# A change to a kernel

A Trainium2 kernel in Tile for eight cores. Each change is traced through the code before it is run; then its result is given, and at the end why.

## The inputs

From the reference program:

~~~python
kernel_name = 'mk_conv_seq_d2_conv_nchw384_r4_2826e3'
~~~

The reference program's inputs, by name, type and shape, before any split over the cores:

~~~text
x: bfloat16 [16, 96, 56, 56]
L0_conv_dw_w: bfloat16 [96, 1, 7, 7]
L0_conv_dw_b: bfloat16 [96]
L0_conv_ln_w: bfloat16 [96]
L0_conv_ln_b: bfloat16 [96]
L0_conv_w1: bfloat16 [96, 384]
L0_conv_b1: bfloat16 [384]
L0_conv_grn_gamma: bfloat16 [384]
L0_conv_grn_beta: bfloat16 [384]
L0_conv_w2: bfloat16 [384, 96]
L0_conv_b2: bfloat16 [96]
L1_conv_weight: bfloat16 [96, 1, 3, 3]
L1_conv_bias: bfloat16 [96]
~~~

## The kernel

This version passes the check below. Lines that stand in the diff are not repeated here, as marked.

~~~python
import numpy as np
from concourse import bass, mybir
from concourse.libnrt import PhysicalAddress, get_dma_mask_from_physical, logical_to_physical_core_id
BF = mybir.dt.bfloat16
F32 = mybir.dt.float32
# ... lines 6 to 28 stand in the diff
        nc.vector.tensor_tensor(out=t[:], in0=y[:], in1=y[:], op=ALU.mult)
        nc.vector.scalar_tensor_tensor(out=t[:], in0=t[:], scalar=-0.5, in1=v, op0=ALU.mult, op1=ALU.mult)
        nc.vector.scalar_tensor_tensor(out=y[:], in0=t[:], scalar=1.5, in1=y[:], op0=ALU.add, op1=ALU.mult)
    return y
def kernel(tc, ins, outs):
    nc = tc.nc
    x, out = ins["x"], outs[0]
    G = [list(range(8))]
    pid = nc.sync.partition_id()
    is0 = pid == 0
    def dap(name, off, dims):
# ... lines 40 to 181 stand in the diff
            nc.vector.scalar_tensor_tensor(out=var[:], in0=S[0:98, 64:96], scalar=1.0 / 96, in1=mu2[:], op0=ALU.mult, op1=ALU.subtract)
            nc.vector.tensor_scalar(out=var[:], in0=var[:], scalar1=0.0, scalar2=1e-6, op0=ALU.max, op1=ALU.add)
# ... lines 184 to 189 stand in the diff
            Rb = dp.tile([128, 392], BF, name=f"Rb{img}", tag="Rb", bufs=1)
            nc.scalar.copy(Rb[:], R[:, 0:392])
            yn = dp.tile([128, 6, 392], BF, name=f"yn{img}", tag="yn", bufs=1)
# ... lines 193 to 201 stand in the diff
                    tl = [ph.tile([128, 2, 512], F32, name=f"h{img}_{h}_{par}_{k}", tag="h") for k in range(2)]
                    for b in range(6):
                        for j in range(4):
                            nc.tensor.matmul(tl[j // 2][:, j % 2, 0:392], lhsT=W1p[32 * j:32 * j + 32, par, b, 128 * h:128 * h + 128], rhs=yn[32 * j:32 * j + 32, b, :], start=b == 0, stop=b == 5, tile_position=(32 * j, 0))
# ... lines 206 to 219 stand in the diff
            den = dp.tile([128, 1], F32, name=f"den{img}", tag="den", bufs=2)
# ... lines 221 to 287 stand in the diff
~~~

## The check

Each version is built for the chip and then run in the instruction-level simulator with its race detector on. The run must end, and the outputs must be finite and agree with the reference within bounds. A version can fail by a data race, a semaphore race, a deadlock, NaN or inf, wrong values, a read of memory that it has not written, or a refusal by the build. The simulator fills memory that was never written with NaN and refuses most reads of bytes that still belong to an earlier tile. Tile gives a tile its slot at its first write; tiles of one tag take their slots in the order in which the code first writes them, while other ready work may be reordered; a deadlock over slots is found when the kernel is built. The race detector takes semaphore waits and drains, with what follows from them, as order. Queue order serves between TensorE's matmuls and transposes, except in the row-tile case below; on another engine it does not order a compute instruction's write after an earlier compute instruction's read, whatever the distance. It also counts as data races, when nothing orders them, two engines on one PSUM bank and 32-partition quadrant, reads included; two matmuls from different row tiles of one tiling mode into one bank and quadrant; and two Pool instructions in which different Q7 cores both read or both write the same 16 partitions, the cores being counted from each operand's start partition. A wait on an engine's compute instruction covers its earlier compute instructions. Most reads of SBUF or PSUM bytes last written under another tensor's name are refused, padding included.

## Change 1, to the kernel above

~~~diff
--- before.py
+++ after.py
@@ -6,23 +6,28 @@
 I32 = mybir.dt.int32
 AF = mybir.ActivationFunctionType
 ALU = mybir.AluOpType
+ET = mybir.EngineType
 HW = 3136
+IMG = 96 * HW
 DELTA = 2.0 ** -17 * (1 - 2.0 ** -6)
 def input_shard_spec():
     return {"x": (("core_a", "core_b", "hbm"), None, None, None)}
 def _consts():
     p = np.arange(128)
-    m16 = (p[:, None] % 16 == np.arange(16)[None]).astype(np.float32)
-    m32 = (p[:, None] % 32 == np.arange(32)[None]).astype(np.float32)
-    ones8 = (p[:, None] // 16 == np.arange(8)[None]).astype(np.float32)
-    ident = np.eye(128, dtype=np.float32)
-    one = np.ones((128, 128), np.float32)
-    mpar = ((p[:, None] // 16) % 2 == np.arange(2)[None]).astype(np.float32)
-    return np.concatenate([m16, m32, ones8, ident, one, mpar], axis=1)
+    s = p // 16
+    m16 = p[:, None] % 16 == np.arange(16)[None]
+    m32 = p[:, None] % 32 == np.arange(32)[None]
+    ones8 = s[:, None] == np.arange(8)[None]
+    ident = np.eye(128)
+    one = np.ones((128, 96))
+    mpar = s[:, None] % 2 == np.arange(2)[None]
+    dym = np.stack([(s[:, None] - par) == np.arange(7)[None] for par in range(2)], 1).reshape(128, 14)
+    edge = np.stack([s >= 3, s >= 1, s <= 6, s <= 4], 1)
+    return np.concatenate([a.astype(np.float32) for a in (m16, m32, ones8, ident, one, mpar, dym, edge)], axis=1)
 def rsqrt(nc, pool, v, shape, iters, name):
     P, W = shape
-    y = pool.tile([P, W], F32, name=name + "_y", tag=name + "_y")
-    t = pool.tile([P, W], F32, name=name + "_t", tag=name + "_t")
+    y = pool.tile([P, W], F32, name=name + "_y", tag=f"ry{W}", bufs=2)
+    t = pool.tile([P, W], F32, name=name + "_t", tag=f"rt{W}", bufs=2)
     nc.vector.tensor_scalar(out=t[:].bitcast(I32), in0=v.bitcast(I32), scalar1=1, scalar2=None, op0=ALU.logical_shift_right)
     nc.vector.tensor_scalar(out=y[:].bitcast(I32), in0=t[:].bitcast(I32), scalar1=-1.0, scalar2=float(0x5F3759DF), op0=ALU.mult, op1=ALU.add)
     for _ in range(iters):
@@ -40,142 +45,186 @@
         h = ins[name]
         return bass.AP(h.tensor if hasattr(h, "tensor") else h, off, dims)
     with tc.sbuf_pool(name="w", bufs=1) as wp, tc.sbuf_pool(name="d", bufs=1) as dp, \
-            tc.psum_pool(name="ps", bufs=4) as pp, tc.psum_pool(name="ph", bufs=2) as ph:
-        CN = 16 + 32 + 8 + 128 + 128 + 2
-        cst = wp.tile([128, CN], BF, name="cst")
-        cdr = nc.inline_tensor(_consts())
+            tc.psum_pool(name="ps", bufs=4) as pp, tc.psum_pool(name="ph", bufs=2) as ph, \
+            tc.manual_schedule(engines={ET.PE, ET.Activation, ET.DVE, ET.SP}):
+        rcv = [[wp.tile([128, 8, 3, 392], BF, name=f"rcv{i}{h}") for h in range(2)] for i in range(2)]
+        C = _consts()
+        cst = wp.tile([128, C.shape[1]], BF, name="cst")
+        cdr = nc.inline_tensor(C)
         nc.gpsimd.dma_start(cst[:], cdr[:, :])
-        m16, m32, ones8 = cst[:, 0:16], cst[:, 16:48], cst[:, 48:56]
-        ident, onesb, mpar = cst[:, 56:184], cst[:, 184:312], cst[:, 312:314]
-        onesf = wp.tile([128, 128], F32, name="onesf")
-        nc.gpsimd.memset(onesf[:], 1.0)
-        mparf = wp.tile([128, 2], F32, name="mparf")
-        nc.vector.tensor_copy(mparf[:], mpar)
-        Wv = wp.tile([128, 6, 2, 7], BF, name="Wv")
-        nc.vector.memset(Wv[:], 0.0)
-        nc.sync.dma_start(out=Wv[0:16, :, 1, :], in_=dap("L0_conv_dw_w", 0, [[49, 16], [784, 6], [1, 7]]))
-        for s in range(1, 7):
-            nc.sync.dma_start(out=Wv[16 * s:16 * s + 16], in_=dap("L0_conv_dw_w", 7 * (s - 1), [[49, 16], [784, 6], [1, 14]]))
-        nc.sync.dma_start(out=Wv[112:128, :, 0, :], in_=dap("L0_conv_dw_w", 42, [[49, 16], [784, 6], [1, 7]]))
+        off = [0]
+        def cut(n):
+            off[0] += n
+            return cst[:, off[0] - n:off[0]]
+        m16, m32, ones8, ident, onesb, mpar = cut(16), cut(32), cut(8), cut(128), cut(96), cut(2)
+        dym, edge = cut(14), cut(4)
         X8 = {}
-        def load_x8(img):
-            for b in range(6):
-                t = dp.tile([128, 56, 56], BF, name=f"x8_{img}_{b}", tag="x8", bufs=6)
-                X8[img, b] = t
+        def load_x8(img, b, eng):
+            t = dp.tile([128, 56, 56], BF, name=f"x8_{img}_{b}", tag="x8", bufs=6)
+            X8[img, b] = t
+            base = img * IMG + 16 * b * HW
+            lo, hi = 0, 55
+            f = t[:].rearrange("p r w -> p (r w)")
+            if img == 0 and b == 0:
+                lo = 3
                 nc.gpsimd.memset(t[:, 0:3, :], 0.0)
-                nc.gpsimd.memset(t[:, 52:56, :], 0.0)
-                for s in range(8):
-                    lo, hi = max(0, 3 - s), min(56, 59 - s)
-                    nc.sync.dma_start(out=t[16 * s:16 * s + 16, lo:hi, :], in_=x[img, 16 * b:16 * b + 16, lo + s - 3:hi + s - 3, :])
-        load_x8(0)
-        def small(name, shape, dims):
+            if img == 1 and b == 5:
+                hi = 52
+                nc.gpsimd.memset(t[:, 52:55, :], 0.0)
+            eng.dma_start(out=f[:, 56 * lo:56 * hi], in_=dap("x", base + 56 * (lo - 3), [[56, 8], [HW, 16], [1, 56 * (hi - lo)]]))
+            if lo:
+                eng.dma_start(out=f[48:128, 0:168], in_=dap("x", base, [[56, 5], [HW, 16], [1, 168]]))
+                eng.dma_start(out=f[16:48, 112:168], in_=dap("x", base, [[56, 2], [HW, 16], [1, 56]]))
+            else:
+                nc.gpsimd.tensor_tensor(out=t[:, 0:4:2, :], in0=t[:, 0:4:2, :], in1=edge[:, 0:2].unsqueeze(2).to_broadcast([128, 2, 56]), op=ALU.mult)
+            if hi != 55:
+                eng.dma_start(out=f[0:80, 56 * 52:56 * 55], in_=dap("x", base + 49 * 56, [[56, 5], [HW, 16], [1, 168]]))
+                eng.dma_start(out=f[80:112, 56 * 52:56 * 53], in_=dap("x", base + 54 * 56, [[56, 2], [HW, 16], [1, 56]]))
+            else:
+                nc.gpsimd.tensor_tensor(out=t[:, 52:56:2, :], in0=t[:, 52:56:2, :], in1=edge[:, 2:4].unsqueeze(2).to_broadcast([128, 2, 56]), op=ALU.mult)
+        def small(name, shape, dims, eng):
             t = wp.tile(shape, BF, name=name + "_s")
-            nc.scalar.dma_start(out=t[:], in_=dap(name, 0, dims))
-            f = wp.tile(shape, F32, name=name + "_f")
+            eng.dma_start(out=t[:], in_=dap(name, 0, dims))
+            return t
+        def col(name, eng):
+            return small(name, [96, 1], [[1, 96], [1, 1]], eng)
+        def hid(name, eng):
+            return small(name, [128, 3], [[1, 128], [128, 3]], eng)
+        def f32(t, shape):
+            f = wp.tile(shape, F32, name=t.name + "_f" if hasattr(t, "name") else None)
             nc.vector.tensor_copy(f[:], t[:])
-            return t, f
-        dwbn, _ = small("L0_conv_dw_b", [96, 1], [[1, 96], [1, 1]])
-        _, lnw = small("L0_conv_ln_w", [96, 1], [[1, 96], [1, 1]])
-        lnb, _ = small("L0_conv_ln_b", [96, 1], [[1, 96], [1, 1]])
-        _, b1 = small("L0_conv_b1", [128, 3], [[1, 128], [128, 3]])
-        _, gam = small("L0_conv_grn_gamma", [128, 3], [[1, 128], [128, 3]])
-        bet, _ = small("L0_conv_grn_beta", [128, 3], [[1, 128], [128, 3]])
-        _, b2 = small("L0_conv_b2", [96, 1], [[1, 96], [1, 1]])
-        cbn, _ = small("L1_conv_bias", [96, 1], [[1, 96], [1, 1]])
-        _, cw = small("L1_conv_weight", [96, 9], [[9, 96], [1, 9]])
-        w1n = wp.tile([96, 384], BF, name="w1n")
-        nc.scalar.dma_start(out=w1n[:], in_=dap("L0_conv_w1", 0, [[384, 96], [1, 384]]))
-        w2n = wp.tile([128, 3, 96], BF, name="w2n")
-        nc.scalar.dma_start(out=w2n[:], in_=dap("L0_conv_w2", 0, [[96, 128], [96 * 128, 3], [1, 96]]))
+            return f
+        dwn = small("L0_conv_dw_w", [96, 7, 7], [[49, 96], [1, 49]], nc.scalar)
+        load_x8(0, 0, nc.sync)
+        load_x8(0, 1, nc.sync)
+        dwbn = col("L0_conv_dw_b", nc.scalar)
+        lnwn = col("L0_conv_ln_w", nc.scalar)
+        w1n = small("L0_conv_w1", [96, 384], [[384, 96], [1, 384]], nc.scalar)
+        for b in range(2, 6):
+            load_x8(0, b, nc.sync)
+        cbn = col("L1_conv_bias", nc.sync)
+        lnb = col("L0_conv_ln_b", nc.sync)
+        b1n = hid("L0_conv_b1", nc.sync)
+        gamn = hid("L0_conv_grn_gamma", nc.sync)
+        bet = hid("L0_conv_grn_beta", nc.sync)
+        b2n = col("L0_conv_b2", nc.sync)
+        cwn = small("L1_conv_weight", [96, 9], [[9, 96], [1, 9]], nc.sync)
+        w2n = small("L0_conv_w2", [128, 3, 96], [[96, 128], [96 * 128, 3], [1, 96]], nc.sync)
         Xn = wp.tile([96, 2, 56, 56], BF, name="Xn")
-        nc.scalar.dma_start(out=Xn[:], in_=x.rearrange("i c h w -> c i h w"))
-        Wc = wp.tile([128, 6, 7, 2, 16], BF, name="Wc")
-        for par in range(2):
-            src = Wv[:, :, 1 - par, :]
-            nc.vector.tensor_tensor(
-                out=Wc[:, :, :, par, :],
-                in0=src.unsqueeze(3).to_broadcast([128, 6, 7, 16]),
-                in1=m16.unsqueeze(1).unsqueeze(1).to_broadcast([128, 6, 7, 16]), op=ALU.mult)
         sel16 = dp.tile([96, 6, 8, 16], BF, name="sel16", tag="t", bufs=2)
         nc.vector.tensor_copy(sel16[:], ident[0:96, 0:96].rearrange("p (b c) -> p b c", b=6).unsqueeze(2).to_broadcast([96, 6, 8, 16]))
-        sel32 = dp.tile([96, 3, 4, 32], BF, name="sel32", tag="y2", bufs=2)
-        nc.vector.tensor_copy(sel32[:], ident[0:96, 0:96].rearrange("p (b c) -> p b c", b=3).unsqueeze(2).to_broadcast([96, 3, 4, 32]))
         def sel(t, b):
             return t[:, b].rearrange("p n k -> p (n k)")
+        wps = pp.tile([128, 512], F32, name="wps", tag="w")
+        for b in range(6):
+            nc.tensor.matmul(wps[:, 49 * b:49 * b + 49], lhsT=sel(sel16, b), rhs=dwn[:].rearrange("p a b -> p (a b)"), start=True, stop=True)
+        Wc = wp.tile([128, 6, 7, 2, 16], BF, name="Wc")
+        wv = wps[:, 0:294].rearrange("p (b y x) -> p b x y", b=6, y=7)
+        for lo, hi in ((0, 1), (1, 6)):
+            n = hi - lo
+            for par in range(2):
+                pr = dp.tile([128, 6, 7, 7], F32, name=f"pr{lo}{par}", tag="sq", bufs=1)
+                ws = dp.tile([128, 6, 7], F32, name=f"ws{lo}{par}", tag="ws", bufs=2)
+                nc.vector.tensor_tensor(out=pr[:, 0:n], in0=wv[:, lo:hi], in1=dym[:, 7 * par:7 * par + 7].unsqueeze(1).unsqueeze(1).to_broadcast([128, n, 7, 7]), op=ALU.mult)
+                nc.vector.tensor_reduce(out=ws[:, 0:n], in_=pr[:, 0:n], axis=mybir.AxisListType.X, op=ALU.add)
+                nc.vector.tensor_tensor(
+                    out=Wc[:, lo:hi, :, par, :],
+                    in0=ws[:, 0:n].unsqueeze(3).to_broadcast([128, n, 7, 16]),
+                    in1=m16.unsqueeze(1).unsqueeze(1).to_broadcast([128, n, 7, 16]), op=ALU.mult)
         vps = pp.tile([128, 512], F32, name="vps", tag="w")
         for b in range(6):
             nc.tensor.matmul(vps[:, b:b + 1], lhsT=sel(sel16, b), rhs=dwbn[:], start=True, stop=True)
-        for b in range(3):
-            nc.tensor.matmul(vps[:, 6 + b:7 + b], lhsT=sel(sel32, b), rhs=cbn[:], start=True, stop=True)
-        vecs = wp.tile([128, 9], F32, name="vecs")
-        nc.vector.tensor_copy(vecs[:], vps[:, 0:9])
-        dwb, cb = vecs[:, 0:6], vecs[:, 6:9]
-        w1s = dp.tile([96, 384], F32, name="w1s", tag="sq", bufs=1)
-        nc.vector.tensor_scalar(out=w1s[:], in0=w1n[:], scalar1=lnw[:, 0:1], scalar2=None, op0=ALU.mult)
-        w1sb = dp.tile([96, 384], BF, name="w1sb", tag="tt", bufs=2)
-        nc.vector.tensor_copy(w1sb[:], w1s[:])
-        cs = pp.tile([128, 512], F32, name="cs", tag="w")
-        nc.tensor.matmul(cs[0:96, 0:384], lhsT=onesb[0:96, 0:96], rhs=w1sb[:], start=True, stop=True)
-        w1c = dp.tile([96, 384], BF, name="w1c", tag="tt", bufs=2)
-        nc.vector.scalar_tensor_tensor(out=w1c[:], in0=cs[0:96, 0:384], scalar=-1.0 / 96, in1=w1s[:], op0=ALU.mult, op1=ALU.add)
+        dwb = wp.tile([128, 6], F32, name="dwb")
+        nc.vector.tensor_copy(dwb[:], vps[:, 0:6])
+        mparf = wp.tile([128, 2], F32, name="mparf")
+        nc.vector.tensor_copy(mparf[:], mpar)
         W1p = wp.tile([128, 2, 6, 384], BF, name="W1p")
-        for b in range(6):
-            wps = pp.tile([128, 512], F32, name=f"wps{b}", tag="w")
-            nc.tensor.matmul(wps[:, 0:384], lhsT=sel(sel16, b), rhs=w1c[:], start=True, stop=True)
-            nc.scalar.activation(W1p[:, 0, b, :], wps[:, 0:384], AF.Copy, scale=mparf[:, 0:1])
-            nc.vector.tensor_scalar(out=W1p[:, 1, b, :], in0=wps[:, 0:384], scalar1=mparf[:, 1:2], scalar2=None, op0=ALU.mult)
         b1p = wp.tile([128, 3], F32, name="b1p")
-        t1 = pp.tile([128, 512], F32, name="t1", tag="w")
-        for h in range(3):
-            nc.tensor.matmul(t1[:, h:h + 1], lhsT=w1n[:, 128 * h:128 * h + 128], rhs=lnb[:], start=True, stop=True)
-        nc.vector.tensor_tensor(out=b1p[:], in0=t1[:, 0:3], in1=b1[:], op=ALU.add)
-        b2p = wp.tile([96, 1], F32, name="b2p")
-        t2 = pp.tile([128, 512], F32, name="t2", tag="w")
-        for h in range(3):
-            nc.tensor.matmul(t2[0:96, 0:1], lhsT=w2n[:, h, :], rhs=bet[:, h:h + 1], start=h == 0, stop=h == 2)
-        nc.vector.scalar_tensor_tensor(out=b2p[:], in0=t2[0:96, 0:1], scalar=-DELTA, in1=b2[:], op0=ALU.add, op1=ALU.add)
-        ab = wp.tile([96, 9], F32, name="ab")
-        pw = wp.tile([96, 9], F32, name="pw")
-        gg = wp.tile([96, 9], F32, name="gg")
-        sg = wp.tile([96, 9], F32, name="sg")
-        nc.vector.tensor_scalar(out=ab[:].bitcast(I32), in0=cw[:].bitcast(I32), scalar1=0x7FFFFFFF, scalar2=None, op0=ALU.bitwise_and)
-        nc.vector.tensor_scalar(out=ab[:], in0=ab[:], scalar1=2.0 ** -14, scalar2=1.0, op0=ALU.max, op1=ALU.min)
-        nc.vector.tensor_scalar(out=pw[:].bitcast(I32), in0=ab[:].bitcast(I32), scalar1=0x7F800000, scalar2=None, op0=ALU.bitwise_and)
-        nc.vector.scalar_tensor_tensor(out=gg[:], in0=pw[:], scalar=2.0 ** 0.5, in1=ab[:], op0=ALU.mult, op1=ALU.is_lt)
-        nc.vector.scalar_tensor_tensor(out=pw[:], in0=gg[:], scalar=1.0, in1=pw[:], op0=ALU.add, op1=ALU.mult)
-        nc.vector.tensor_scalar(out=sg[:], in0=cw[:], scalar1=0.0, scalar2=None, op0=ALU.is_lt)
-        nc.vector.scalar_tensor_tensor(out=sg[:], in0=cw[:], scalar=0.0, in1=sg[:], op0=ALU.is_gt, op1=ALU.subtract)
-        nc.vector.tensor_tensor(out=pw[:], in0=pw[:], in1=sg[:], op=ALU.mult)
-        W2d = wp.tile([96, 9, 32], BF, name="W2d")
-        nc.vector.tensor_tensor(out=W2d[:], in0=pw[:].unsqueeze(2).to_broadcast([96, 9, 32]), in1=m32[0:96].unsqueeze(1).to_broadcast([96, 9, 32]), op=ALU.mult)
-        bq = wp.tile([128, 3], F32, name="bq")
-        nc.vector.tensor_scalar(out=bq[:], in0=cb, scalar1=-DELTA, scalar2=192.0, op0=ALU.add, op1=ALU.add)
-        nc.vector.tensor_scalar(out=bq[:], in0=bq[:], scalar1=-192.0, scalar2=-32768.0, op0=ALU.add, op1=ALU.max)
-        nc.vector.tensor_scalar(out=bq[:], in0=bq[:], scalar1=32767.0, scalar2=None, op0=ALU.min)
+        P = {}
+        def setup_w1():
+            lnw = f32(lnwn, [96, 1])
+            w1s = dp.tile([96, 384], F32, name="w1s", tag="sq", bufs=1)
+            nc.vector.tensor_scalar(out=w1s[:], in0=w1n[:], scalar1=lnw[:, 0:1], scalar2=None, op0=ALU.mult)
+            w1sb = dp.tile([96, 384], BF, name="w1sb", tag="tt", bufs=2)
+            nc.vector.tensor_copy(w1sb[:], w1s[:])
+            yield
+            cs = pp.tile([128, 512], F32, name="cs", tag="w")
+            nc.tensor.matmul(cs[0:96, 0:384], lhsT=onesb[0:96, 0:96], rhs=w1sb[:], start=True, stop=True)
+            w1c = dp.tile([96, 384], BF, name="w1c", tag="tt", bufs=2)
+            nc.vector.scalar_tensor_tensor(out=w1c[:], in0=cs[0:96, 0:384], scalar=-1.0 / 96, in1=w1s[:], op0=ALU.mult, op1=ALU.add)
+            yield
+            for b in range(6):
+                q = pp.tile([128, 512], F32, name=f"w1q{b}", tag="w")
+                nc.tensor.matmul(q[:, 0:384], lhsT=sel(sel16, b), rhs=w1c[:], start=True, stop=True)
+                nc.scalar.activation(W1p[:, 0, b, :], q[:, 0:384], AF.Copy, scale=mparf[:, 0:1])
+                nc.vector.tensor_scalar(out=W1p[:, 1, b, :], in0=q[:, 0:384], scalar1=mparf[:, 1:2], scalar2=None, op0=ALU.mult)
+                if b % 3 == 2:
+                    yield
+        def setup_rest():
+            b1 = f32(b1n, [128, 3])
+            gam = f32(gamn, [128, 3])
+            b2 = f32(b2n, [96, 1])
+            cw = f32(cwn, [96, 9])
+            sel32 = dp.tile([96, 3, 4, 32], BF, name="sel32", tag="y2", bufs=2)
+            nc.vector.tensor_copy(sel32[:], ident[0:96, 0:96].rearrange("p (b c) -> p b c", b=3).unsqueeze(2).to_broadcast([96, 3, 4, 32]))
+            q = pp.tile([128, 512], F32, name="q1", tag="w")
+            for h in range(3):
+                nc.tensor.matmul(q[:, h:h + 1], lhsT=w1n[:, 128 * h:128 * h + 128], rhs=lnb[:], start=True, stop=True)
+            for b in range(3):
+                nc.tensor.matmul(q[:, 3 + b:4 + b], lhsT=sel(sel32, b), rhs=cbn[:], start=True, stop=True)
+            for h in range(3):
+                nc.tensor.matmul(q[0:96, 6:7], lhsT=w2n[:, h, :], rhs=bet[:, h:h + 1], start=h == 0, stop=h == 2)
+            nc.vector.tensor_tensor(out=b1p[:], in0=q[:, 0:3], in1=b1[:], op=ALU.add)
+            b2p = wp.tile([96, 1], F32, name="b2p")
+            nc.vector.scalar_tensor_tensor(out=b2p[:], in0=q[0:96, 6:7], scalar=-DELTA, in1=b2[:], op0=ALU.add, op1=ALU.add)
+            bq = wp.tile([128, 3], F32, name="bq")
+            nc.vector.tensor_scalar(out=bq[:], in0=q[:, 3:6], scalar1=-DELTA, scalar2=192.0, op0=ALU.add, op1=ALU.add)
+            nc.vector.tensor_scalar(out=bq[:], in0=bq[:], scalar1=-192.0, scalar2=-32768.0, op0=ALU.add, op1=ALU.max)
+            nc.vector.tensor_scalar(out=bq[:], in0=bq[:], scalar1=32767.0, scalar2=None, op0=ALU.min)
+            ab, pw, gg, sg = (wp.tile([96, 9], F32, name=n) for n in ("ab", "pw", "gg", "sg"))
+            nc.vector.tensor_scalar(out=ab[:].bitcast(I32), in0=cw[:].bitcast(I32), scalar1=0x7FFFFFFF, scalar2=None, op0=ALU.bitwise_and)
+            nc.vector.tensor_scalar(out=ab[:], in0=ab[:], scalar1=2.0 ** -14, scalar2=1.0, op0=ALU.max, op1=ALU.min)
+            nc.vector.tensor_scalar(out=pw[:].bitcast(I32), in0=ab[:].bitcast(I32), scalar1=0x7F800000, scalar2=None, op0=ALU.bitwise_and)
+            nc.vector.scalar_tensor_tensor(out=gg[:], in0=pw[:], scalar=2.0 ** 0.5, in1=ab[:], op0=ALU.mult, op1=ALU.is_lt)
+            nc.vector.scalar_tensor_tensor(out=pw[:], in0=gg[:], scalar=1.0, in1=pw[:], op0=ALU.add, op1=ALU.mult)
+            nc.vector.tensor_scalar(out=sg[:], in0=cw[:], scalar1=0.0, scalar2=None, op0=ALU.is_lt)
+            nc.vector.scalar_tensor_tensor(out=sg[:], in0=cw[:], scalar=0.0, in1=sg[:], op0=ALU.is_gt, op1=ALU.subtract)
+            nc.vector.tensor_tensor(out=pw[:], in0=pw[:], in1=sg[:], op=ALU.mult)
+            W2d = wp.tile([96, 9, 32], BF, name="W2d")
+            nc.vector.tensor_tensor(out=W2d[:], in0=pw[:].unsqueeze(2).to_broadcast([96, 9, 32]), in1=m32[0:96].unsqueeze(1).to_broadcast([96, 9, 32]), op=ALU.mult)
+            P.update(gam=gam, b2p=b2p, bq=bq, W2d=W2d)
+            yield
+        onesf = wp.tile([128, 128], F32, name="onesf")
+        nc.gpsimd.memset(onesf[:], 1.0)
         Z = wp.tile([96, 58, 56], BF, name="Z")
-        nc.vector.memset(Z[:, 0:1, :], 0.0)
-        nc.vector.memset(Z[:, 57:58, :], 0.0)
+        nc.gpsimd.memset(Z[:, 0:1, :], 0.0)
+        nc.gpsimd.memset(Z[:, 57:58, :], 0.0)
         st = {}
         def conv1(img):
             y = dp.tile([128, 6, 392], BF, name=f"y{img}", tag="y", bufs=2)
             S = pp.tile([128, 512], F32, name=f"S{img}", tag="w")
-            order = [3, 0, 1, 2, 4, 5, 6]
+            y2s = {}
+            def stats(b):
+                for q in range(2):
+                    for t in range(4):
+                        src = (y[:, b] if q == 0 else y2s[b][:])[:, 98 * t:98 * t + 98]
+                        nc.tensor.matmul(S[0:98, 64 * q + 8 * t:64 * q + 8 * t + 8], lhsT=src, rhs=ones8, start=(b, t, q) == (0, 0, 0), stop=(b, t, q) == (5, 3, 1))
             for b in range(6):
                 xt = X8[img, b]
                 ps = pp.tile([128, 512], F32, name=f"c1_{img}_{b}", tag="w")
-                for n, dx in enumerate(order):
+                for n, dx in enumerate([3, 0, 1, 2, 4, 5, 6]):
                     w0, w1_ = max(0, 3 - dx), min(56, 59 - dx)
                     for j in range(4):
                         o = ps[32 * j:32 * j + 32, 0:392].rearrange("p (i w) -> p i w", w=56)[:, :, w0:w1_]
                         r = xt[:, 14 * j:14 * j + 14:2, w0 + dx - 3:w1_ + dx - 3]
                         nc.tensor.matmul(o, lhsT=Wc[:, b, dx].rearrange("p a c -> p (a c)"), rhs=r, start=n == 0, stop=n == 6, tile_position=(0, 32 * j))
                 nc.scalar.activation(y[:, b, :], ps[:, 0:392], AF.Identity, bias=dwb[:, b:b + 1])
-                y2 = dp.tile([128, 392], BF, name=f"y2_{img}_{b}", tag="y2", bufs=2)
-                nc.vector.tensor_tensor(out=y2[:], in0=y[:, b, :], in1=y[:, b, :], op=ALU.mult)
-                for t in range(4):
-                    for q in range(2):
-                        src = (y[:, b] if q == 0 else y2[:])[:, 98 * t:98 * t + 98]
-                        nc.tensor.matmul(S[0:98, 64 * q + 8 * t:64 * q + 8 * t + 8], lhsT=src, rhs=ones8, start=(b, t, q) == (0, 0, 0), stop=(b, t, q) == (5, 3, 1))
+                y2s[b] = dp.tile([128, 392], BF, name=f"y2_{img}_{b}", tag="y2", bufs=2)
+                nc.vector.tensor_tensor(out=y2s[b][:], in0=y[:, b, :], in1=y[:, b, :], op=ALU.mult)
+                if b:
+                    stats(b - 1)
+                yield
+            stats(5)
             mu2 = dp.tile([98, 32], F32, name=f"mu2{img}", tag="mu2", bufs=2)
             var = dp.tile([98, 32], F32, name=f"var{img}", tag="var", bufs=2)
             nc.scalar.activation(mu2[:], S[0:98, 0:32], AF.Square, scale=1.0 / 96)
@@ -184,6 +233,7 @@
             rs = rsqrt(nc, dp, var[:], (98, 32), 3, f"ln{img}")
             rx = dp.tile([98, 32, 16], BF, name=f"rx{img}", tag="t", bufs=2)
             nc.vector.tensor_copy(rx[:], rs[:].unsqueeze(2).to_broadcast([98, 32, 16]))
+            yield
             R = pp.tile([128, 512], F32, name=f"R{img}", tag="w")
             for t in range(4):
                 nc.tensor.matmul(R[:, 98 * t:98 * t + 98], lhsT=rx[:, 8 * t:8 * t + 8, :].rearrange("p g c -> p (g c)"), rhs=ident[0:98, 0:98], start=True, stop=True)
@@ -193,9 +243,11 @@
             for b in range(6):
                 nc.vector.tensor_tensor(out=yn[:, b, :], in0=y[:, b, :], in1=Rb[:], op=ALU.mult)
             st[img, "yn"] = yn
+            yield
         def pw1(img):
             yn = st[img, "yn"]
             g = dp.tile([128, 3, 4, 2, 392], BF, name=f"g{img}", tag="g", bufs=2)
+            st[img, "g"] = g
             ss = dp.tile([128, 3, 4], F32, name=f"ss{img}", tag="ss", bufs=2)
             for h in range(3):
                 for par in range(2):
@@ -206,14 +258,21 @@
                     for k in range(2):
                         go = g[:, h, 2 * k:2 * k + 2, par, :]
                         nc.scalar.activation(go, tl[k][:, :, 0:392], AF.Gelu, bias=b1p[:, h:h + 1])
-                        sq = dp.tile([128, 2, 392], BF, name=f"sq{img}_{h}_{par}_{k}", tag="sq", bufs=1)
-                        nc.vector.scalar_tensor_tensor(out=sq[:], in0=go, scalar=1.0, in1=go, op0=ALU.mult, op1=ALU.mult, accum_out=ss[:, h, 2 * par + k:2 * par + k + 1])
-            st[img, "g"] = g
+                    for k in range(2):
+                        go = g[:, h, 2 * k:2 * k + 2, par, :]
+                        acc = ss[:, h, 2 * par + k:2 * par + k + 1]
+                        sq = dp.tile([128, 2, 392], BF, name=f"sq{img}_{h}_{par}_{k}", tag="sqa" if (k and par) else "sq", bufs=1)
+                        if k and par:
+                            nc.scalar.activation(sq[:], go, AF.Square, accum_out=acc)
+                        else:
+                            nc.vector.scalar_tensor_tensor(out=sq[:], in0=go, scalar=1.0, in1=go, op0=ALU.mult, op1=ALU.mult, accum_out=acc)
+                    yield
             s1 = dp.tile([128, 3], F32, name=f"s1{img}", tag="s1", bufs=2)
             nc.vector.tensor_reduce(out=s1[:], in_=ss[:], axis=mybir.AxisListType.X, op=ALU.add)
             rr = rsqrt(nc, dp, s1[:], (128, 3), 3, f"gr{img}")
             gx = dp.tile([128, 3], F32, name=f"gx{img}", tag="gx", bufs=2)
             nc.vector.tensor_tensor(out=gx[:], in0=s1[:], in1=rr[:], op=ALU.mult)
+            yield
             tot = pp.tile([128, 512], F32, name=f"tot{img}", tag="w")
             for h in range(3):
                 nc.tensor.matmul(tot[:, 0:1], lhsT=onesf[:], rhs=gx[:, h:h + 1], start=h == 0, stop=h == 2)
@@ -221,67 +280,123 @@
             nc.vector.tensor_scalar(out=den[:], in0=tot[:, 0:1], scalar1=1.0 / 384, scalar2=1e-6, op0=ALU.mult, op1=ALU.add)
             nc.vector.reciprocal(den[:], den[:])
             sc = dp.tile([128, 3], F32, name=f"sc{img}", tag="sc", bufs=2)
-            nc.vector.scalar_tensor_tensor(out=sc[:], in0=gx[:], scalar=den[:, 0:1], in1=gam[:], op0=ALU.mult, op1=ALU.mult)
+            nc.vector.scalar_tensor_tensor(out=sc[:], in0=gx[:], scalar=den[:, 0:1], in1=P["gam"][:], op0=ALU.mult, op1=ALU.mult)
             nc.vector.tensor_scalar(out=sc[:], in0=sc[:], scalar1=1.0, scalar2=None, op0=ALU.add)
             w2s = dp.tile([128, 3, 96], BF, name=f"w2s{img}", tag="w2s", bufs=2)
             for h in range(3):
                 nc.vector.tensor_scalar(out=w2s[:, h, :], in0=w2n[:, h, :], scalar1=sc[:, h:h + 1], scalar2=None, op0=ALU.mult)
             st[img, "w2s"] = w2s
-        def back(img):
+            yield
+        def back(img, cc):
             g, w2s = st[img, "g"], st[img, "w2s"]
-            O = dp.tile([128, 3, 784], BF, name=f"O{img}", tag="O", bufs=2)
-            for j in range(4):
-                for par in range(2):
-                    zp = pp.tile([128, 512], F32, name=f"z{img}_{j}_{par}", tag="w")
-                    for h in range(3):
-                        nc.tensor.matmul(zp[0:96, 0:392], lhsT=w2s[:, h, :], rhs=g[:, h, j, par, :], start=h == 0, stop=h == 2)
-                    t = dp.tile([96, 7, 56], F32, name=f"t{img}_{j}_{par}", tag="t", bufs=2)
-                    r0 = 14 * j + par
-                    nc.vector.scalar_tensor_tensor(out=t[:], in0=zp[0:96, 0:392].rearrange("p (i w) -> p i w", w=56), scalar=b2p[:, 0:1], in1=Xn[:, img, r0:14 * j + 14:2, :], op0=ALU.add, op1=ALU.add)
-                    t2 = dp.tile([96, 7, 56], BF, name=f"tt{img}_{j}_{par}", tag="tt", bufs=2)
-                    nc.vector.tensor_scalar(out=t2[:], in0=t[:], scalar1=192.0, scalar2=-192.0, op0=ALU.add, op1=ALU.add)
-                    nc.vector.tensor_scalar(out=Z[:, 1 + r0:1 + 14 * j + 14:2, :], in0=t2[:], scalar1=-32768.0, scalar2=32767.0, op0=ALU.max, op1=ALU.min)
+            def zc(j, par):
+                zp = pp.tile([128, 512], F32, name=f"z{img}_{j}_{par}", tag="w")
+                for h in range(3):
+                    nc.tensor.matmul(zp[0:96, 0:392], lhsT=w2s[:, h, :], rhs=g[:, h, j, par, :], start=h == 0, stop=h == 2)
+                t = dp.tile([96, 7, 56], F32, name=f"t{img}_{j}_{par}", tag="t", bufs=2)
+                r0 = 14 * j + par
+                nc.vector.scalar_tensor_tensor(out=t[:], in0=zp[0:96, 0:392].rearrange("p (i w) -> p i w", w=56), scalar=P["b2p"][:, 0:1], in1=Xn[:, img, r0:14 * j + 14:2, :], op0=ALU.add, op1=ALU.add)
+                t2 = dp.tile([96, 7, 56], BF, name=f"tt{img}_{j}_{par}", tag="tt", bufs=2)
+                nc.vector.tensor_scalar(out=t2[:], in0=t[:], scalar1=192.0, scalar2=-192.0, op0=ALU.add, op1=ALU.add)
+                nc.vector.tensor_scalar(out=Z[:, 1 + r0:1 + 14 * j + 14:2, :], in0=t2[:], scalar1=-32768.0, scalar2=32767.0, op0=ALU.max, op1=ALU.min)
             taps = [(1, 1)] + [(dy, dx) for dy in range(3) for dx in range(3) if (dy, dx) != (1, 1)]
-            for hf in range(2):
-                c2 = [pp.tile([128, 512], F32, name=f"c2_{img}_{hf}_{b}", tag="w") for b in range(3)]
+            def c2(hf):
+                c = [pp.tile([128, 512], F32, name=f"c2_{img}_{hf}_{b}", tag="w") for b in range(3)]
+                O = rcv[img][hf]
                 for n, (dy, dx) in enumerate(taps):
                     w0, w1_ = max(0, 1 - dx), min(56, 57 - dx)
                     for j in range(4):
                         for b in range(3):
-                            o = c2[b][32 * j:32 * j + 32, 0:392].rearrange("p (i w) -> p i w", w=56)[:, :, w0:w1_]
-                            r0 = 14 * j + 7 * hf + dy
-                            nc.tensor.matmul(o, lhsT=W2d[32 * b:32 * b + 32, 3 * dy + dx, :], rhs=Z[32 * b:32 * b + 32, r0:r0 + 7, w0 + dx - 1:w1_ + dx - 1], start=n == 0, stop=n == 8, tile_position=(32 * b, 32 * j))
+                            o = c[b][32 * j:32 * j + 32, 0:392].rearrange("p (i w) -> p i w", w=56)[:, :, w0:w1_]
+                            r0 = 28 * hf + 7 * j + dy
+                            nc.tensor.matmul(o, lhsT=P["W2d"][32 * b:32 * b + 32, 3 * dy + dx, :], rhs=Z[32 * b:32 * b + 32, r0:r0 + 7, w0 + dx - 1:w1_ + dx - 1], start=n == 0, stop=n == 8, tile_position=(32 * b, 32 * j))
+                    if n == 4:
+                        yield
                 for b in range(3):
-                    nc.scalar.activation(O[:, b, 392 * hf:392 * hf + 392], c2[b][:, 0:392], AF.Identity, bias=bq[:, b:b + 1])
-            return O
-        rcv = wp.tile([128, 7, 2, 3, 784], BF, name="rcv")
-        def store(dst_img, src):
-            for j in range(4):
-                nc.sync.dma_start(out=out[dst_img].rearrange("(b c) (q r) w -> q c b (r w)", b=3, q=4)[j], in_=src[32 * j:32 * j + 32], cond=is0)
-        def send(cc, img, O):
-            if True:
-                for arm in tc.SwitchCoreId([mybir.EngineType.Pool], n=256):
-                    me = arm.logical % 8
-                    dst = logical_to_physical_core_id(arm.logical - me, arm.node_id_4, trn_type="TRN2")
-                    src = int(arm) % 128
-                    pa = PhysicalAddress.from_phys(dst, node_id=arm.node_id_4)
-                    if me != 0:
-                        cc.remote_dma(rcv[:, me - 1, img], O[:], remote_sem=cc.sems[img], pid=pa.pnc, routing_id=pa.rid, dma_engine_mask=get_dma_mask_from_physical(src, dst))
-                    else:
-                        if img == 0:
-                            cc.wait_entry_barrier(synchronizes=[rcv[:]])
-                        tot = sum(bin(get_dma_mask_from_physical(logical_to_physical_core_id(arm.logical + r, arm.node_id_4, trn_type="TRN2"), dst)).count("1") for r in range(1, 8))
-                        cc.wait_inc(cc.sems[img], tot, acquire=[rcv[:, :, img]])
-            store(img, O[:])
-            for r in range(1, 8):
-                store(2 * r + img, rcv[:, r - 1, img])
-        with tc.collective(replica_groups=G, shared_outs=[rcv[:]], sems=2) as cc:
-            conv1(0)
-            pw1(0)
-            load_x8(1)
-            conv1(1)
-            O0 = back(0)
-            send(cc, 0, O0)
-            pw1(1)
-            O1 = back(1)
-            send(cc, 1, O1)
+                    nc.scalar.activation(O[:, 0, b, :], c[b][:, 0:392], AF.Identity, bias=P["bq"][:, b:b + 1])
+                send(cc, img, hf)
+                yield
+            for k in range(5):
+                zc(k // 2, k % 2)
+                yield
+            yield from c2(0)
+            for k in range(5, 8):
+                zc(k // 2, k % 2)
+                yield
+            yield from c2(1)
+        def send(cc, img, hf):
+            R = rcv[img][hf]
+            sem = cc.sems[2 * img + hf]
+            for arm in tc.SwitchCoreId([ET.Pool], n=256):
+                me = arm.logical % 8
+                def phys(r):
+                    return logical_to_physical_core_id(arm.logical - me + r, arm.node_id_4, trn_type="TRN2")
+                dst, src = phys(0), int(arm) % 128
+                pa = PhysicalAddress.from_phys(dst, node_id=arm.node_id_4)
+                if me != 0:
+                    cc.remote_dma(R[:, me], R[:, 0], remote_sem=sem, pid=pa.pnc, routing_id=pa.rid, dma_engine_mask=get_dma_mask_from_physical(src, dst))
+                else:
+                    if (img, hf) == (0, 0):
+                        cc.wait_entry_barrier(synchronizes=[r[:] for q in rcv for r in q])
+                    tot = sum(bin(get_dma_mask_from_physical(phys(r), dst)).count("1") for r in range(1, 8))
+                    cc.wait_inc(sem, tot, acquire=[R[:]])
+            od = out.rearrange("(r i) (b c) (f q h) w -> i f b q c r (h w)", i=2, b=3, f=2, q=4)
+            for b in range(3):
+                for j in range(4):
+                    nc.sync.dma_start(out=od[img, hf, b, j], in_=R[32 * j:32 * j + 32, :, b, :], cond=is0)
+        def run(*gens):
+            gens = list(gens)
+            while gens:
+                for q in list(gens):
+                    try:
+                        next(q)
+                    except StopIteration:
+                        gens.remove(q)
+        def take(q, n):
+            for _ in range(n):
+                next(q)
+        with tc.collective(replica_groups=G, shared_outs=[r[:] for q in rcv for r in q], sems=4) as cc:
+            cA = conv1(0)
+            sw = setup_w1()
+            take(cA, 2)
+            take(sw, 1)
+            take(cA, 1)
+            take(sw, 1)
+            take(cA, 1)
+            take(sw, 1)
+            take(cA, 1)
+            take(sw, 1)
+            take(cA, 1)
+            run(setup_rest())
+            run(cA)
+            for b in range(6):
+                load_x8(1, b, nc.sync)
+                if b == 2:
+                    nc.sync.dma_start(out=Xn[:], in_=x.rearrange("i c h w -> c i h w"))
+            pA, cB = pw1(0), conv1(1)
+            for n in range(4):
+                take(pA, 1)
+                take(cB, 1)
+            take(pA, 2)
+            take(cB, 1)
+            take(pA, 1)
+            take(cB, 1)
+            take(pA, 1)
+            run(cB)
+            bA = back(0, cc)
+            pB = pw1(1)
+            take(bA, 1)
+            take(pB, 1)
+            take(bA, 2)
+            take(pB, 1)
+            take(bA, 2)
+            take(pB, 1)
+            take(bA, 2)
+            take(pB, 1)
+            take(bA, 3)
+            take(pB, 2)
+            take(bA, 1)
+            take(pB, 1)
+            run(bA)
+            run(pB)
+            run(back(1, cc))
~~~

### Trace

1. Hunks in order.
 - Constants: `one` shrinks to 96 columns, and `dym` (14) and `edge` (4) are added. `rsqrt` tags become `ry{W}`/`rt{W}`, bufs=2.
 - Setup: `manual_schedule`, four `rcv[i][h]` tiles, `cut`, the new `load_x8`, and `dwn` with PSUM `wps` forming `Wc`. Setup becomes generators, and the `Z` memsets move to Pool.
 - `conv1`: statistics lag one block, q runs outside t, and yields are added.
 - `pw1`: tag `sqa`, with an ACT Square carrying `accum_out`.
 - `back`/`send`: conv halves are 28-row bands written to `R[:, 0]`; four semaphores; 12 stores per half.
 - Driver: `take`/`run` interleaving.

2. Constants. The concatenation widths are 16, 32, 8, 128, 96, 2, 14, 4 = 300. `cut` takes 16, 32, 8, 128, 96, 2, then 14, 4, in the same order. `onesb[0:96, 0:96]` fits in 96 columns. Agreed.

3. `load_x8` bounds. Partition 16s+c, row r must hold x row r+s-3.
 - The main DMA starts at `base + 56 * (lo - 3)` with step 56 per s.
 - For image 0, block 0, lo=3 gives offset 0, not a negative one. Rows 0:3 are memset; s=3..7 get 168 elements from row s-3. Then `f[16:48, 112:168]` gives s=1,2 row 2, from x rows 0 and 1.
 - For image 1, block 5, hi=52 makes the last x row 51+7-3=55, in bounds. The first patch covers s=0..4 (last row 54+4-3=55); the second gives s=5,6 row 52, from x rows 54 and 55.
 - Other blocks read into a neighbouring channel and then mask. Row 0 needs s>=3, row 2 s>=1, row 52 s<=6, row 54 s<=4: exactly the four `edge` columns. The spilled values are finite, so the product with 0 is 0.

4. Is row 55, or an unmasked odd row, read? Convolution takes `14 * j:14 * j + 14:2`, rows 0, 2, ..., 54. Row 55 is never touched. Rows 1 and 53 hold stray values that no matmul reads. The Pool products are SBUF only and start at partition 0, so each Q7 core keeps its own partitions.

5. DMA shapes: source [8,16,n] against destination [128,n]. The earlier code already copied [16,6,14] into `Wv[16 * s:16 * s + 16]`, a [16,6,2,7] view, so equal element order suffices there. The partition-side split is the DRAM side's, and the SBUF side keeps partitions in dim 0, as the Trainium skill's DMA engines page demands.

6. `Wc`. `wps` gets six 49-column one-shot groups in one bank. A later start clears bits but not data, and none accumulates. `wv` reads columns 0:294, all written. `dym` picks y=s-par, and the reduction over y leaves w[s-par, x]. The old code took row s for par 0 and row s-1 for par 1, zero outside: the same weights. The reduction is fp32.

7. Generator counts.
 - `setup_w1` yields 4 times and 4 are taken.
 - `cA` is taken 2+1+1+1+1=6 of 8.
 - `pA` yields 6+1+1=8 and 4+2+1+1=8 are taken. `cB` is taken 6 of 8.
 - `bA` yields 5+2+3+2=12 and 11 are taken. `pB` is taken 7 of 8.
 - No stray StopIteration. `st[0,"w2s"]` is set before `back(0)` first runs, and `P` is filled by `run(setup_rest())` before `pw1`.

8. Slots in SBUF.
 - `y2` (bufs=2): at block b, y2[b-1] and y2[b] live, and b-2 was consumed by `stats` one step earlier. `sel32` comes after block 5: it takes y2_4's slot, since `stats(4)` has already been issued, while y2_5 waits for `stats(5)`.
 - `t`: `sel16` lives through `w1q5`; rx0 takes the second slot; rx1 replaces `sel16`.
 - `sq` (bufs=1): four `pr`, then `w1s` until `w1c`, then the `pw1` scratch. Nothing else takes `sq` between. `sqa` has one writer, ACT.
 - `yn` (bufs=1): yn1 is written in `run(cB)`, after all six `pA` matmul steps.

9. PSUM. `w` has 4 banks and `ph` 2×2, in all 8. `S` is first written at `stats(0)`, and then three banks rotate. In `back`, three `c` tiles are held over the yield at n==4. After `bA` step 6, step 7 follows at once; after step 11 only `pB` step 7 runs, which computes `gx` and opens no `tot`. Row tile b of `c2` has its own bank, and j its own quadrant. `pw1` keeps one bank per row tile j.

10. `stats` order: the first matmul is still (0,0,0) and the last (5,3,1). Only the first clears the bank; the other columns overwrite on clear bits and then accumulate. The PSUM page of the Trainium skill allows disjoint columns with one `first_mm`.

11. `Z` rows for `c2(0)`: the last index read is 21+2+6=29, image row 28. `zc` k=4 (j=2, par 0) writes rows 28, 30, ..., 40; k=0..3 write 0..27. `Z[0]` and `Z[57]` come from memsets. `c2(1)` follows all eight pieces. The output split `(f q h)` gives row 28f+7q+h, matching `28 * hf + 7 * j`.

12. Collective. Peer m writes `R[:, m]` on core 0, and core 0's ACT writes `R[:, 0]`: disjoint. Each (img, hf) has its own semaphore, so no wait can be met by another round. The barrier names all four tiles before the first receipt, and `acquire=[R[:]]` precedes the stores that read every slot. The source `R[:, 0]` is fully written, 3×392 per partition. Peers skip stores through `cond=is0`. SP order holds loads before stores, and no peer waits on core 0's stores.

13. Space in bytes, padded to 32.
 - `w`: rcv 75264, cst 608, dwn 128, nine small columns 288, w1n 768, w2n 576, Xn 12544, Wc 2688, W1p 9216, five vectors (dwb, mparf, b1p, b2p, bq) 160, five fp32 copies 192, ab/pw/gg/sg 256, W2d 576, onesf 512, Z 6496: 110272.
 - `d`: x8 37632, t 3136, sq and sqa 3136, ws 384, tt and y2 3200, rsqrt 640, y 9408, mu2/var 512, Rb 800, yn 4704, g 37632, ss 128, s1/gx/den/sc 256, w2s 1152: 102720.
 - Sum 212992, which is 208 KiB exactly: 224 less the 16 KiB scratch. It fits with nothing to spare; the skill's SBUF page calls that figure approximate, so this is the thinnest margin.

14. ACT `accum_out` writes `ss[:, h, 3]`, and DVE writes columns 0..2. All 12 columns exist before the reduction. `W1p` has ACT and DVE both reading one bank `q`, which Tile serializes within a tile.

15. Weighing: no certain fault is found. The riskiest new access is the remote write into `R[:, me]` beside the local `R[:, 0]`, closed by the disjoint slots. The exact fill of SBUF is the main residual risk, as a refusal by the build. The forecast is a pass.

Verdict before the run: it passes the check (chance of passing: 75 in 100).

### Result

The version was refused by the build.

~~~text
ValueError: Not enough space for pool "d" with 100.3125 kb per partition, max_allocated=0 in MemoryType.SB. There was 100.15625 kb per partition left
Pool allocated at kernel.py:62
~~~

## Trying a fix

Step 13 found the total but assumed the wrong ceiling. Its 102720 bytes for pool `d` are the message's 100.3125 kb. The 100.15625 kb left are 102560 bytes, so its exact fill of 208 KiB overruns by 160 bytes. The `ws` slots can be shared.

~~~diff
--- before.py
+++ after.py
@@ -125,5 +125,5 @@
             for par in range(2):
                 pr = dp.tile([128, 6, 7, 7], F32, name=f"pr{lo}{par}", tag="sq", bufs=1)
-                ws = dp.tile([128, 6, 7], F32, name=f"ws{lo}{par}", tag="ws", bufs=2)
+                ws = dp.tile([128, 6, 7], F32, name=f"ws{lo}{par}", tag="Rb", bufs=1)
                 nc.vector.tensor_tensor(out=pr[:, 0:n], in0=wv[:, lo:hi], in1=dym[:, 7 * par:7 * par + 7].unsqueeze(1).unsqueeze(1).to_broadcast([128, n, 7, 7]), op=ALU.mult)
                 nc.vector.tensor_reduce(out=ws[:, 0:n], in_=pr[:, 0:n], axis=mybir.AxisListType.X, op=ALU.add)
~~~

Two `ws` slots of 192 bytes disappear, and `Rb` already holds 800, so `d` falls to 102336 bytes, 224 below what was left. All four `ws` tiles are read by DVE before `Rb0` is first written, and each is fully covered in the part that is read, so one slot brings no deadlock. The risk is a fault that the refusal hid, such as one in the stores, the interleaving or the collective. Chance of passing: 72 in 100.

The patched version passed the check.

The run confirms that the patched version fits and passes; it was not run on a chip. Sharing the `Rb` slot removes 384 bytes, so the patch cures the shortage. It gives up the second `ws` buffer, but successive `ws` tiles are written and read only by DVE. `bufs=1` on `ws` would alone save 192 bytes, more than the shortage. The run does not measure the spare of 224.

## Why change 1 failed

The builder charges each tag its largest padded tile times its buffers, and `w` before `d`. The Trainium skill's SBUF page gives usable space only as about 208 KiB; what takes the last bytes below it is not shown. Summed the same way, the kernel before the change took 101120 and 110176 bytes, 1696 less in all, which kept it within the space. The larger `rcv` (9408 bytes more) is balanced by the removed `O` (9408 bytes). The growth comes from the new tags `sqa` (1568) and `ws` (384), less 256 bytes over the rest of `w`.

On a chip. The build refuses this version, so no program exists and nothing reaches a chip.

The trace in hindsight. Step 13 went wrong in its conclusion, not in its addition. It wrote "It fits with nothing to spare", treating 208 KiB as an exact limit although the same step called the figure approximate.

Nothing printed showed that every byte up to 212992 can be allocated. The printed code gave the zero margin before the run; the size of the shortage became visible only with the message. Step 15 named the SBUF fill as the main residual risk, yet the forecast was a pass at 75.

The yield counts of step 7, the slot order of step 8 and the PSUM count of step 9 recount as written. The patched version, which passed, keeps those lines except for the `ws` slot.

To carry over. When a change, by larger tiles, new tags or more buffers, brings the padded per-partition sum of all SBUF pools open at the same time up to the approximate 208 KiB, forecast a refusal by the build unless some bytes are clearly spare. An exact fit against an approximate limit does not close the question.
